# A change to a kernel

A Trainium2 kernel in raw Bass. Each change is traced through the code before it is run; then its result is given, and at the end why.

## The inputs

From the reference program:

~~~python
kernel_name = 'mk_conv_attn_hybrid_d2_conv_nchw128_r2_04ec46'
~~~

The reference program's inputs, by name, type and shape:

~~~text
x: float32 [8, 64, 32, 32]
L0_conv_offset_w: float32 [18, 64, 3, 3]
L0_conv_offset_b: float32 [18]
L0_conv_weight: float32 [64, 64, 3, 3]
L0_conv_bias: float32 [64]
L1_attn_w_q: float32 [1024, 64]
L1_attn_w_k: float32 [1024, 64]
L1_attn_w_v: float32 [1024, 64]
L1_attn_w_o: float32 [64, 1024]
L1_ffn_sigma: float32 [16]
L1_ffn_phi: float32 [2048, 16]
L1_ffn_M_u: float32 [4, 3, 64, 64]
L1_ffn_M_phi_plus: float32 [4, 16, 64, 64]
L1_ffn_M_phi_minus: float32 [4, 16, 64, 64]
L1_ffn_log_weights: float32 [4]
L1_ffn_gumbel: float32 [4]
~~~

## The kernel

This version passes the check below. Parts that the changes do not touch are left out, as marked.

~~~python
from contextlib import ExitStack
import numpy as np
import concourse.bass as bass
from concourse import mybir
F32 = mybir.dt.float32
BF16 = mybir.dt.bfloat16
F32R = mybir.dt.float32r
I32 = mybir.dt.int32
ALU = mybir.AluOpType
ACT = mybir.ActivationFunctionType
AX = mybir.AxisListType
P = 128
B, C, H, W = 8, 64, 32, 32
S = H * W
# ... lines 15 to 18 left out
PIX = HP * HP
NCH = -(-PIX // P)
FRONT = HP + 1
HEADS, E = 16, 64
# ... lines 23 to 25 left out
HB = 512
# ... lines 27 to 31 left out
    def __init__(self, eng, sem, base=0):
        self.eng, self.sem, self.base, self.n = eng, sem, base, 0
# ... lines 34 to 37 left out
def wait_apart(eng, sem, value, apart):
    eng.wait_ge(sem, value)
    eng.sem_inc(apart, 1)
def open_memory(nc, ctx, stage):
    def sb(name, shape, dt=F32):
        return ctx.enter_context(nc.sbuf_tensor(f"{stage}_{name}", shape, dt))
    def ps(name, shape, dt=F32):
        return ctx.enter_context(nc.psum_tensor(f"{stage}_{name}", shape, dt))
    def sem(name):
        return ctx.enter_context(nc.semaphore(f"{stage}_{name}"))
    return sb, ps, sem
def offsets_stage(nc, m, d):
    with ExitStack() as ctx:
        sb, ps, sem = open_memory(nc, ctx, "offsets")
# ... lines 52 to 73 left out
        psO = ps("psO", [P, 2, HB])
        psP = ps("psP", [P, 3, HB])
        psT = ps("psT", [P, HB])
        psA = ps("psA", [P, HB])
# ... lines 78 to 97 left out
        with nc.Block() as block:
            @block.vector
            def _(dve):
# ... lines 101 to 103 left out
                dve.sem_inc(s_pixps, 3)
                dve.sem_inc(s_loop, 1)
                dve.sem_inc(s_offread, 1)
                dve.sem_inc(s_offS, 1)
                dve.sem_inc(s_pixT, 3)
        with nc.Block() as block:
            @block.sync
            def _(sp):
# ... lines 112 to 127 left out
                with sp.Fori(0, G) as g:
                    sp.wait_ge(s_pixT, 3 * g + 3 + 3)
                    for corner in range(4):
                        shift = HP * (corner // 2) + corner % 2
                        rows = d.table[FRONT - shift:FRONT - shift + B * PIX].rearrange(
                            "(g b r) k c -> g b r k c", b=2, r=PIX)
                        for b in range(2):
                            full = (NCH - 1) * P
                            sp.dma_start(
                                rows[g, b, 0:full, corner, :].rearrange("(n p) c -> p n c", p=P),
                                pixT[:, 0:NCH - 1, 64 * b:64 * b + 64]).then_inc(s_table, 16)
                            sp.dma_start(rows[g, b, full:PIX, corner, :],
                                         pixT[0:PIX - full, NCH - 1, 64 * b:64 * b + 64]).then_inc(s_table, 16)
                    sp.wait_ge(s_table, 256 * g + 256)
                    sp.sem_inc(s_loop, 1)
                sp.wait_ge(s_const, 64)
            @block.vector
            def _(dve):
                do = Chain(dve, s_dve)
                dve.wait_ge(s_x, 16 * G)
                for g in range(G):
                    for h in range(2):
                        ins = dve.bn_stats(stats[:, g, h, :], m.X[:, g, h * HB:(h + 1) * HB])
# ... lines 151 to 155 left out
                dve.sem_inc(s_mv, 1)
                dve.wait_ge(s_avg, 1)
                do(dve.tensor_copy(mean[:, :], psA[:, 0:G]))
                do(dve.tensor_tensor(dev[:, :], mv[:, :, 0], mean[:, :], ALU.subtract))
                do(dve.tensor_tensor(dev[:, :], dev[:, :], dev[:, :], ALU.mult))
                do(dve.tensor_tensor(var[:, :], mv[:, :, 1], dev[:, :], ALU.add))
                dve.sem_inc(s_sq, 1)
                dve.wait_ge(s_avg, 2)
                do(dve.tensor_scalar(var[:, :], psA[:, G:2 * G], GN_EPS, None, ALU.add))
                dve.sem_inc(s_sq, 1)
# ... lines 166 to 169 left out
                with dve.Fori(0, G) as g:
                    step = Chain(dve, s_dve, g * N + do.n)
                    dve.wait_ge(s_pixps, 3 * g + 3)
                    dve.tensor_scalar(xpad[:, 1:H + 1, 1:W + 1], m.X[:, g, :].rearrange("p (h w) -> p h w", h=H),
                                      mean[:, bass.ds(g, 1)], rstd[:, bass.ds(g, 1)], ALU.subtract,
# ... lines 175 to 179 left out
                    dve.sem_inc(s_offread, 1)
# ... lines 181 to 186 left out
                    step(dve.tensor_tensor(f_, f_, ab_, ALU.subtract))
                    step(dve.tensor_scalar(f_, f_, float(H - 1), None, ALU.min))
                    step(dve.tensor_tensor(far_, a_, f_, ALU.subtract))
# ... lines 190 to 207 left out
            def _(pe):
# ... lines 209 to 214 left out
                with pe.Fori(0, G) as g:
                    pe.wait_ge(s_xpad, g + 1)
                    pe.wait_ge(s_offS, g + 1)
                    for half in range(2):
                        for tap in range(K2):
                            r, c = H // 2 * half + tap // 3, tap % 3
                            ins = pe.matmul(psO[0:36, half, :], offw[:, tap, :], xpad[:, r:r + H // 2, c:c + W],
# ... lines 222 to 239 left out
            def _(act):
# ... lines 241 to 243 left out
                with act.Fori(0, G) as g:
# ... lines 245 to 248 left out
                    for k, w, n in ((0, 4, P), (1, 4, P), (2, 1, P), (2, 1, PIX - (NCH - 1) * P)):
# ... lines 250 to 254 left out
                        ins = act.activation(pixT[0:n, first:first + w, :].rearrange("p a b -> p (a b)"),
                                             psP[0:n, k, (first % 4) * P:(first % 4 + w) * P], ACT.Copy)
                        if k < 2 or n < P:
                            ins.then_inc(s_pixT, 1)
def deform_stage(nc, m, d):
    with ExitStack() as ctx:
        sb, ps, sem = open_memory(nc, ctx, "deform")
# ... lines 262 to 264 left out
        half = sb("half", [P, K2, 2, C])
# ... lines 266 to 268 left out
        psT = ps("psT", [P, 2, 2, HB])
        psR = ps("psR", [P, 2, HB])
# ... lines 271 to 307 left out
        with nc.Block() as block:
            @block.vector
            def _(dve):
# ... lines 311 to 315 left out
                dve.sem_inc(s_st, 16)
                dve.sem_inc(s_xtst, 16)
                dve.sem_inc(s_gfree[0], 1)
                dve.sem_inc(s_gfree[1], 1)
                dve.sem_inc(s_smpT, 2)
                dve.sem_inc(s_evac, 2)
                dve.sem_inc(s_res, 2)
                dve.sem_inc(s_out, 2)
        with nc.Block() as block:
# ... lines 325 to 359 left out
            def _(dve):
# ... lines 361 to 363 left out
                dve.tensor_tensor(ws[:, 1, :, :], wf[:, :, :], ws[:, 0, :, :].bitcast(F32), ALU.subtract).then_inc(s_wh, 1)
                N = 8
                with dve.Fori(0, G) as g:
                    with dve.Fori(0, NT) as t:
                        for r in range(2):
# ... lines 369 to 374 left out
                            step(dve.tensor_tensor(half[:, :, :, :].rearrange("p k q c -> p k (q c)"),
                                                   gat[:, r, :, 0:2, :].rearrange("p k q c -> p k (q c)"),
                                                   gat[:, r, :, 2:4, :].rearrange("p k q c -> p k (q c)"), ALU.add))
                            dve.sem_inc(s_gfree[r], 1)
                            dve.wait_ge(s_smpT, 2 * it + r + 1)
                            dve.tensor_tensor(smp[:, r, :].rearrange("p (k c) -> p k c", k=K2), half[:, :, 0, :],
                                              half[:, :, 1, :], ALU.add).then_inc(s_smp, 1)
# ... lines 382 to 387 left out
                        dve.sem_inc(s_apart, 1)
# ... lines 389 to 392 left out
                        dve.sem_inc(s_var, 1)
                        dve.wait_ge(s_std, it + 1)
                        step(dve.reciprocal(rstd[:, :], std[:, :]))
                        for r in range(2):
                            ins = dve.tensor_scalar(xn[:, r, :], m.T[:, 2 * g + (r + 1), t, :], mv[:, r, 0:1], rstd[:, r:r + 1],
                                                    ALU.subtract, ALU.mult)
# ... lines 399 to 403 left out
                        dve.tensor_tensor(xt[:, :, C + 1:P], xn[:, :, 1:C], xt[:, :, 1:C].bitcast(F32),
                                          ALU.subtract).then_inc(s_xtl, 1)
                        dve.wait_ge(s_xh, it + 1)
                        dve.tensor_tensor(xT[C:P, :, :], psX[0:C, :, :], xT[0:C, :, :].bitcast(F32),
                                          ALU.subtract).then_inc(s_xT, 1)
# ... lines 409 to 434 left out
            def _(act):
                with act.Fori(0, G) as g:
                    with act.Fori(0, NT) as t:
                        it = g * NT + t
                        act.wait_ge(s_res, 2 * it + 2)
                        act.activation(xs[:, :], m.X[:, g, bass.ds(t * P, P)], ACT.Copy).then_inc(s_xs, 1)
                        for r in range(2):
                            n = it * 2 + r
                            act.wait_ge(s_smpT, n + 3)
                            act.wait_ge(s_res, n + 1)
                            act.activation(smpT[:, r, 0:4, :].rearrange("p k n -> p (k n)"), psT[:, r, 0, :], ACT.Copy)
                            act.activation(smpT[0:C, r, 4, :], psT[0:C, r, 1, 0:P], ACT.Copy).then_inc(s_evac, 1)
                        for r in range(2):
                            n = it * 2 + r
                            act.wait_ge(s_res, n + 3)
                            act.activation(m.T[:, g * 2 + (r + 1), t, :], psR[:, r, 0:C], ACT.Copy).then_inc(s_out, 1)
                        act.wait_ge(s_var, it + 1)
                        act.activation(std[:, :], var[:, :], ACT.Sqrt).then_inc(s_std, 1)
# ... lines 453 to 472 stand in the diff
        [(3, NS - 1, u) for units in UNITS[1] for u in units if u[0] in ("max", "row")]
N_BODY, N_AHEAD = len(ORDER), len(AHEAD)
assert N_BODY % SLOTS == 0
BY_ACT = ("S", "row")
def reads_before(units, n, by_act):
    return sum((u[0] in BY_ACT) == by_act for _, _, u in units[:n])
ACT_AHEAD, DVE_AHEAD = reads_before(AHEAD, N_AHEAD, True), reads_before(AHEAD, N_AHEAD, False)
ACT_BODY, DVE_BODY = reads_before(ORDER, N_BODY, True), reads_before(ORDER, N_BODY, False)
def columns(step):
    tiles = STEPS[step]
    if len(tiles) == 1:
        width = S - P * tiles[0]
        lead = HB - width // 2 if width > HB else 0
        return lead, [(tiles[0], P * tiles[0], lead, lead + width)]
    if tiles[0] > tiles[1]:
        return P, [(tiles[0], S - 2 * P, 0, 2 * P), (tiles[1], P * tiles[1], 2 * P, 2 * P + S - P * tiles[1])]
    first = S - P * tiles[0]
    return 0, [(tiles[0], P * tiles[0], 0, first), (tiles[1], P * tiles[1], first, first + S - P * tiles[1])]
def by_bank(first, end):
    return [(max(first, c), min(end, c + HB)) for c in range(0, S, HB) if max(first, c) < min(end, c + HB)]
def widths(step):
    return sum(S - P * j for j in STEPS[step])
def places(kind):
    return [i for i, (_, _, u) in enumerate(ORDER) if u[0] == kind]
def attention_stage(nc, m, d):
    NIT = B * HEADS // BODY_HEADS
    CB = HEADS // BODY_HEADS
    poff, pstep, ptot = {}, [], 0
    for tiles in STEPS:
        if tiles[0] % 4 == 3:
            ptot += P
        pstep.append(ptot)
        for j in tiles:
            poff[j] = ptot
            ptot += S - P * j
    with ExitStack() as ctx:
        sb, ps, sem = open_memory(nc, ctx, "attention")
        xb = sb("xb", [P, 2, S], F32R)
        wt = sb("wt", [P, 2, 2, 4, P], F32R)
        xt = sb("xt", [P, NT, P], F32R)
        wo = sb("wo", [P, HEADS, E + 1])
        cosT = sb("cosT", [P, S])
        sinT = sb("sinT", [P, S])
        KA = sb("KA", [P, 4, S], F32R)
        QA = sb("QA", [P, 4, S], F32R)
        KB = sb("KB", [P, 4, S], F32R)
        QB = sb("QB", [P, 4, S], F32R)
# ... lines 520 to 525 stand in the diff
        yT = sb("yT", [P, 2, S])
        scaled = sb("scaled", [P, 2, NT, C])
        mx = sb("mx", [P, 2, NT])
        mx_b = sb("mx_b", [P, 2, NT, 2], BF16)
        rec = sb("rec", [P, NT])
        identb = sb("identb", [P, P], BF16)
        mask_f = sb("mask_f", [P, 2, P])
        mask_b = sb("mask_b", [P, 2, P], BF16)
        wvd = yT[0:C, :, :].rearrange("p a (h n) -> p (a h) n", n=P)
        wv = tA[0:C, :, :].rearrange("p a (h n) -> p (a h) n", n=C)
        wod = tB[0:C, :, :].rearrange("p a (h n) -> p (a h) n", n=C)
        pss = ps("pss", [P, SLOTS, S])
        psY = ps("psY", [P, S])
        s_const = sem("const")
        s_init = sem("init")
        s_zero = sem("zero")
        s_ones = sem("ones")
        s_apart = sem("apart")
        s_in = [sem("in0"), sem("in1")]
        s_full = sem("full")
        s_act = sem("act")
        s_dve = sem("dve")
        s_wv = sem("wv")
        s_diff = sem("diff")
        s_wvo = sem("wvo")
        s_xt = [sem("xt0"), sem("xt1")]
        s_pv = sem("pv")
        s_lo = sem("lo")
# ... lines 554 to 561 stand in the diff
        s_y = sem("y")
        with nc.Block() as block:
            @block.sync
            def _(sp):
                sp.dma_start(wv[:, :, :], d.wv).then_inc(s_wv, 16)
                sp.dma_start(wod[:, :, :], d.wo).then_inc(s_wv, 16)
                sp.dma_start(cosT[:, :], d.cos).then_inc(s_const, 16)
                sp.dma_start(sinT[:, :], d.sin).then_inc(s_const, 16)
                sp.dma_start(mask_f[:, :, :], d.masks).then_inc(s_const, 16)
                sp.wait_ge(s_wv, 32)
                sp.wait_ge(s_const, 48)
            @block.tensor
            def _(pe):
                pe.wait_ge(s_diff, 3)
                for h in range(HEADS):
                    ins = pe.matmul(pss[:, 0, C * h:C * h + C], wvd[:, h, :], wod[:, h, :], start=True, stop=True)
                ins.then_inc(s_wvo, 1)
            @block.scalar
            def _(act):
                act.wait_ge(s_init, 2)
                act.wait_ge(s_wvo, 1)
                act.activation(wo[:, :, 0:E], pss[:, 0, :].rearrange("p (h e) -> p h e", h=HEADS), ACT.Copy).then_inc(s_wvo, 1)
            @block.gpsimd
            def _(pool):
                pool.memset(wo[:, :, :], 0.0).then_inc(s_init, 1)
                pool.wait_ge(s_init, 1)
                pool.memset(wo[0:1, :, E:E + 1], 1.0).then_inc(s_init, 1)
# ... lines 589 to 594 left out
            def _(dve):
# ... lines 596 to 598 left out
                for n in range(2):
                    dve.tensor_tensor(wvd[:, :, C * n + 1:C * n + C], wv[:, :, 1:C],
                                      wv[:, :, 0:1].to_broadcast([C, HEADS, C - 1]), ALU.subtract).then_inc(s_diff, 1)
                for t in (QB, KB):
                    dve.memset(t[E:P, 0:4:2, :].bitcast(F32), 0.0)
                    dve.memset(t[0:E, 1:4:2, :].bitcast(F32), 0.0).then_inc(s_zero, 1)
                dve.wait_ge(s_zero, 2)
                dve.memset(KB[E:E + 2, 0:4:2, :].bitcast(F32), 1.0)
                dve.memset(KB[0:2, 1:4:2, :].bitcast(F32), 1.0).then_inc(s_zero, 1)
                dve.tensor_copy(identb[:, :], m.ident[:, :]).then_inc(s_zero, 1)
                dve.wait_ge(s_const, 48)
                dve.tensor_copy(mask_b[:, :, :], mask_f[:, :, :]).then_inc(s_zero, 1)
                dve.sem_inc(s_lo, 2 + NS)
                dve.sem_inc(s_sum, 2)
                dve.sem_inc(s_H, 2)
                dve.sem_inc(s_T, 2)
        with nc.Block() as block:
            @block.sync
            def _(sp):
                def load(r, image, pair):
# ... lines 619 to 631 stand in the diff
                load(0, 0, 0)
# ... lines 633 to 640 stand in the diff
                with sp.Fori(0, B) as b:
# ... lines 642 to 649 stand in the diff
                    for half in range(2):
                        sp.wait_ge(s_pv, BODY_HEADS * NS * CB * b + (BODY_HEADS * NS * CB + NS - 2 + 2 * half))
# ... lines 652 to 658 stand in the diff
            def _(pe):
                def unit(h, u, slot, it, head=None):
                    kind = u[0]
                    out = pss[:, slot, :]
                    nh = (h + 1) % BODY_HEADS
                    pp = 1 - h // 2
# ... lines 665 to 671 stand in the diff
                                for p0, p1 in by_bank(c0, c1):
                                    pe.matmul(out[:, p0:p1], kt[:, h, P * kt_:P * kt_ + P],
                                              qt[:, h, q0 + p0 - c0:q0 + p1 - c0], start=(a == 0), stop=(a == 1))
                            d0 = c0 + P * kt_ - q0
                            ins = pe.matmul(out[:, d0:d0 + P], identb[:, :], mask_b[:, 1, :], start=False, stop=True,
# ... lines 677 to 684 stand in the diff
                            for p0, p1 in by_bank(first, first + width):
                                p1 = max(p1, p0 + 2 * P)
                                pe.matmul(out[:, p0:p1], QA[:, nh, i * P:(i + 1) * P], KA[:, nh, p0 - first:p1 - first],
                                          start=True, stop=True)
                            first += width
                            ins = pe.matmul(out[:, first - P:first], identb[:, :], mask_b[:, 0, :],
                                            start=False, stop=True, skip_group_check=True)
                    elif kind == "row":
                        pe.wait_ge(s_mx, 2 * BODY_HEADS * it + 2 * h + 4)
                        for i in range(NT):
                            ins = pe.matmul(out[0:2, i * P:(i + 1) * P], mx_b[:, nh % 2, i, :], identb[:, :],
                                            start=True, stop=True)
                    elif kind == "rope":
                        w, c = divmod(u[1], 2)
                        if u[1] == 0:
                            pe.wait_ge(s_in[pp], 32 * (it + 1 + h // 2))
                        for a in range(2):
                            for part in range(2):
                                ins = pe.matmul(out[:, a * HB:(a + 1) * HB], wt[:, pp, part, 2 * (1 - w) + a, :],
                                                xb[:, pp, c * HB:(c + 1) * HB], start=(part == 0), stop=(part == 1))
                    elif kind == "out":
                        project(out, (h - 1) % 2, BODY_HEADS * it + h + 1, head)
                        return
                    ins.then_inc(s_full, 1)
                def project(out, buffer, count, head):
                    pe.wait_ge(s_y, count)
                    for t in range(NT):
                        ins = pe.matmul(out[:, t * P:t * P + E + 1], yT[:, buffer, t * P:(t + 1) * P], wo[:, head, :],
                                        start=True, stop=True)
                    ins.then_inc(s_full, 1)
                keys = [kt_ for tiles in STEPS for kt_ in tiles]
                last_key = [kt_ for kt_ in keys if kt_ < 4][-1], keys[-1]
                def pv(it, h, j, b=None):
                    pe.wait_ge(s_lo, BODY_HEADS * NS * it + NS * h + j + 3 + NS)
                    if j == 0 and (h >= 0):
                        pe.wait_ge(s_y, BODY_HEADS * it + h + 1)
                    if h == 0 and STEPS[j][0] in (0, 4):
                        pe.wait_ge(s_xt[STEPS[j][0] // 4], 16 * b + 16)
                    for kt_ in STEPS[j]:
                        q = poff[kt_] - P * kt_
                        for a, (cols, pr) in enumerate(((P, probs_h), (C, probs_l))):
                            for c0, c1 in by_bank(P * kt_, S):
                                c0 = min(c0, c1 - 2 * P)
                                ins = pe.matmul(psY[0:cols, c0:c1], xt[:, kt_, 0:cols], pr[:, q + c0:q + c1],
                                                start=(a == 0 and j == 0),
                                                stop=(a == 1 and kt_ == last_key[c1 // HB - 1]),
                                                skip_group_check=True)
                    ins.then_inc(s_pv, 1)
                def pv_due(it, n, place, b):
                    h, j, _ = ORDER[n]
                    if (j, place) in PV_AT:
                        step = PV_AT[j, place]
                        pv(it, h - (step < 0), step % NS, b)
                for n, (h, _, u) in enumerate(AHEAD):
                    if n >= SLOTS:
                        by_act = AHEAD[n - SLOTS][2][0] in BY_ACT
                        pe.wait_ge(s_act if by_act else s_dve, reads_before(AHEAD, n - SLOTS, by_act) + 1)
                    unit(h, u, n % SLOTS, -1)
                    if u == ("rope", 3):
                        pe.wait_ge(s_xt[0], 16)
                        pe.wait_ge(s_xt[1], 16)
                        for j in range(NS - PV_LAG):
                            pv(0, -1, j)
                with pe.Fori(0, B) as b:
                    with pe.Fori(0, CB) as c:
                        it = b * CB + c
                        for n, (h, j, u) in enumerate(ORDER):
                            pv_due(it, n, "before" if u[0] == "S" else None, b)
# ... lines 753 to 760 left out
                            unit(h, u, (N_AHEAD + n) % SLOTS, it, (BODY_HEADS * c + HEADS - 1) % HEADS if h == 0 else BODY_HEADS * c + (h - 1))
                            pv_due(it, n, "after" if u[0] == "S" else None, b)
                            pv_due(it, n, "end" if n + 1 == N_BODY or ORDER[n + 1][2][0] == "S" else None, b)
                for j in range(NS - PV_LAG, NS):
                    pv(NIT, -1, j)
                pe.wait_ge(s_act, NIT * ACT_BODY + ACT_AHEAD)
                pe.wait_ge(s_dve, NIT * DVE_BODY + DVE_AHEAD)
                project(pss[:, 0, :], 1, BODY_HEADS * NIT + 1, HEADS - 1)
            @block.scalar
            def _(act):
                def leave(it, h):
                    act.wait_ge(s_pv, BODY_HEADS * NS * it + NS * h + 2 * NS)
                    act.activation(yT[:, h % 2, :], psY[:, :], ACT.Copy).then_inc(s_y, 1)
                def unit(h, u, slot, n, it):
                    nh = (h + 1) % BODY_HEADS
                    if u[0] == "S":
                        j = u[1]
                        width = widths(j)
                        lead, _ = columns(j)
                        act.wait_ge(s_full, n + 1)
                        act.wait_ge(s_lo, BODY_HEADS * NS * it + NS * h + j + 1 + NS)
                        act.activation(probs[:, j % 2, 0:width], pss[:, slot, lead:lead + width], ACT.Exp,
                                       scale=float(E) ** -0.5)
                        act.wait_ge(s_pv, BODY_HEADS * NS * it + NS * h + j + 1)
                        act.activation(probs_h[:, pstep[j]:pstep[j] + width], pss[:, slot, lead:lead + width], ACT.Exp,
                                       scale=float(E) ** -0.5).then_inc(s_act, 1)
                    if u[0] == "row":
# ... lines 788 to 803 stand in the diff
                        unit(h, u, (N_AHEAD + n) % SLOTS, it * N_BODY + (N_AHEAD + n), it)
# ... lines 805 to 811 stand in the diff
                def scale_out(slot, buffer, before):
                    out = pss[:, slot, :].rearrange("p (t c) -> p t c", t=NT)
                    dve.reciprocal(rec[:, :], out[:, :, E]).then_inc(s_rec, 1)
                    wait_apart(dve, s_T, before + 1, s_apart)
                    dve.wait_ge(s_rec, before + 1)
                    dve.tensor_tensor(scaled[:, buffer, :, :], out[:, :, 0:E],
                                      rec[:, :].unsqueeze(2).to_broadcast([P, NT, E]), ALU.mult).then_inc(s_dve, 1)
                def unit(h, u, slot, n, R, before=None):
                    nh = (h + 1) % BODY_HEADS
                    if u[0] not in BY_ACT:
                        dve.wait_ge(s_full, n + 1)
                    if u[0] == "max":
                        first = 0
                        for i in u[1:]:
                            ins = dve.tensor_reduce(mx[:, nh % 2, i:i + 1], pss[:, slot, first:first + (i + 1) * P], AX.X,
# ... lines 827 to 829 left out
                    if u[0] == "rope":
                        r = u[1]
                        cols = slice((r % 2) * HB, (r % 2 + 1) * HB)
                        dve.wait_ge(s_sum, R + r + 1)
                        dve.tensor_tensor(tA[:, r % 2, :], pss[:, slot, 0:HB], cosT[:, cols], ALU.mult)
                        dve.tensor_tensor(tB[:, r % 2, :], pss[:, slot, HB:2 * HB], sinT[:, cols],
                                          ALU.mult).then_inc(s_dve, 1)
                    if u[0] == "out":
                        scale_out(slot, h % 2, before)
                def split_maxima(h, seen, before):
                    nh = (h + 1) % BODY_HEADS
                    dve.wait_ge(s_dve, seen)
                    dve.tensor_copy(mx_b[:, nh % 2, :, 0], mx[:, nh % 2, :]).then_inc(s_mx, 1)
                    dve.wait_ge(s_mx, before + 1)
                    dve.tensor_tensor(mx_b[:, nh % 2, :, 1], mx[:, nh % 2, :], mx_b[:, nh % 2, :, 0],
                                      ALU.subtract).then_inc(s_mx, 1)
                for n, (h, _, u) in enumerate(AHEAD):
# ... lines 847 to 849 left out
                with dve.Fori(0, B) as b:
                    with dve.Fori(0, CB) as c:
                        it = b * CB + c
                        for n, (h, j, u) in enumerate(ORDER):
                            unit(h, u, (N_AHEAD + n) % SLOTS, it * N_BODY + (N_AHEAD + n), 8 * it + (4 if h < 2 else 8),
                                 BODY_HEADS * it + h)
                            if u == LAST_MAX[h % 2]:
                                split_maxima(h, it * DVE_BODY + (DVE_AHEAD + MAX_READ[h]), 2 * BODY_HEADS * it + 2 * h + 2)
                            if n + 1 == N_BODY or ORDER[n + 1][2][0] == "S":
                                at = reads_before(ORDER, ORDER.index((h, j, ("S", j))), True) + 1
                                dve.wait_ge(s_act, it * ACT_BODY + (ACT_AHEAD + at))
                                cols = slice(pstep[j], pstep[j] + widths(j))
                                dve.tensor_tensor(probs_l[:, cols], probs[:, j % 2, 0:widths(j)],
                                                  probs_h[:, cols].bitcast(F32), ALU.subtract).then_inc(s_lo, 1)
                dve.wait_ge(s_full, N_AHEAD + N_BODY * NIT + 1)
                scale_out(0, 0, BODY_HEADS * NIT)
            @block.gpsimd
            def _(pool):
# ... lines 868 to 891 stand in the diff
                    wait_apart(pool, s_T, before + 2, s_apart)
                    wait_apart(pool, s_dve, read, s_apart)
# ... lines 894 to 907 stand in the diff
                add_out(NIT * DVE_BODY + (DVE_AHEAD + 1), 0, B, BODY_HEADS * NIT)
def after(h, kind, by_act, back=0):
    n = [i for i, (hh, _, u) in enumerate(ORDER) if hh == h % BODY_HEADS and u[0] == kind][-1]
    return reads_before(ORDER, n + 1, by_act) - ((ACT_BODY if by_act else DVE_BODY) if h < 0 else 0)
ROW_READ = [after(h - 1, "row", True) for h in range(BODY_HEADS)]
MAX_READ = [after(h, "max", False) for h in range(BODY_HEADS)]
SEGMENTS = [(0, 64, 3), (64, 128, 2), (128, 256, 1), (256, 512, 0)]
LN_AT = 8
PHI = HB + 2 * P
def spectral_stage(nc, m, d):
    with ExitStack() as ctx:
        sb, ps, sem = open_memory(nc, ctx, "spectral")
        mix = sb("mix", [P, KF, NSC, 2, 2, C], F32R)
        mixu = sb("mixu", [P, 2, NSC, 3, P])
        sig = sb("sig", [P, KF])
# ... lines 923 to 943 left out
        def norm(dve, g, count):
# ... lines 945 to 949 left out
            dve.sem_inc(s_apart, 1)
# ... lines 951 to 955 left out
            dve.sem_inc(s_var, 1)
            dve.wait_ge(s_std, count + 1)
            step(dve.reciprocal(rstd[:, :, :], std[:, :, :]))
            for t in range(NT):
                for b in range(2):
                    ins = dve.tensor_scalar(un[:, t, b, :], m.T[:, 2 * g + (1 + b), t, :], mv[:, t, b, 0:1],
                                            rstd[:, t, b:b + 1], ALU.subtract, ALU.mult)
# ... lines 963 to 966 left out
        with ExitStack() as pre:
# ... lines 968 to 985 left out
            with nc.Block() as block:
                @block.sync
                def _(sp):
# ... lines 989 to 992 left out
                    for h in range(2):
                        rows = slice(C * h, C * h + C)
                        sp.dma_start(mp[rows], d.mpp).then_inc(s_w, 16)
                        sp.dma_start(mm[rows], d.mpm).then_inc(s_w, 16)
                        sp.dma_start(mu[rows], d.mu).then_inc(s_w, 16)
# ... lines 998 to 1004 left out
                def _(pool):
# ... lines 1006 to 1008 left out
                    for n in range(2 * NSC):
                        i, odd = divmod(n, 2)
                        if n >= 2:
                            pool.wait_ge(s_cum, n - 1)
                        pool.tensor_tensor(part[:, odd], mp[:, i], mm[:, i], ALU.subtract if odd else ALU.add).then_inc(s_part, 1)
                @block.scalar
                def _(act):
# ... lines 1016 to 1022 left out
                    for n in range(2 * NSC):
                        i, odd = divmod(n, 2)
                        act.wait_ge(s_cum, n + 1)
                        act.activation(mix[:, :, i, odd, 0, :], cum[:, odd], ACT.Copy).then_inc(s_mh, 1)
                @block.vector
                def _(dve):
# ... lines 1029 to 1032 left out
                    dve.tensor_tensor(phis[:, 1, :], phif[:, :], phis[:, 0, :].bitcast(F32), ALU.subtract).then_inc(s_phi, 1)
# ... lines 1034 to 1037 left out
                    do(dve.tensor_scalar(lw[:, :], lw[:, :], top[:, 0:1], None, ALU.subtract))
                    dve.sem_inc(s_ex, 1)
# ... lines 1040 to 1046 left out
                    for i in range(NSC):
                        do(dve.tensor_tensor(hard[:, i:i + 1], eq[:, i:i + 1], open_[:, :], ALU.mult))
                        do(dve.tensor_tensor(open_[:, :], open_[:, :], hard[:, i:i + 1], ALU.subtract))
                    do(dve.tensor_tensor(w[:, :], hard[:, :], soft[:, :], ALU.subtract))
# ... lines 1051 to 1053 left out
                    def lower(n):
                        i, odd = divmod(n, 2)
                        dve.wait_ge(s_mh, n + 1)
                        do(dve.tensor_tensor(mix[:, :, i, odd, 1, :], cum[:, odd], mix[:, :, i, odd, 0, :].bitcast(F32),
                                             ALU.subtract))
                    for n in range(2 * NSC):
                        i, odd = divmod(n, 2)
# ... lines 1061 to 1066 left out
                        if odd:
# ... lines 1068 to 1072 left out
                            for h in range(2):
                                rows = slice(C * h, C * h + C)
                                ins = dve.tensor_copy(mixu[rows, h, i, :, 0:C], cumu[rows])
                            do(ins)
                        if n:
                            lower(n - 1)
                    lower(2 * NSC - 1)
# ... lines 1080 to 1082 left out
        up = sb("up", [P, 2, 2, 4, P], F32R)
        tz = sb("tz", [P, 2, 2, 2, P + HB + 1], F32R)
        eo = sb("eo", [P, 2, 2, 2, 2, HB], F32R)
        low = sb("low", [C, 4 * HB])
        fin = sb("fin", [C, 2, HB, 2])
        acc = ps("acc", [P, 4 * HB])
        psE = ps("psE", [P, 4, HB])
# ... lines 1090 to 1094 left out
        s_up = sem("up")
# ... lines 1096 to 1100 left out
        s_low = sem("low")
# ... lines 1102 to 1104 left out
        def segment(c, rows=slice(0, P)):
            lo, hi, _ = SEGMENTS[c]
            return acc[rows, 4 * lo:4 * hi].rearrange("p (a n) -> p a n", a=4)
        with nc.Block() as block:
# ... lines 1109 to 1113 left out
            def _(dve):
                dve.memset(uT[:, 0:2], 0.0).then_inc(s_zero, 1)
                dve.sem_inc(s_full, 8)
                dve.sem_inc(s_lo, 4)
                dve.sem_inc(s_mix, 2)
                dve.sem_inc(s_fin, 1)
                dve.sem_inc(s_out, 16)
        with nc.Block() as block:
            @block.sync
            def _(sp):
                with sp.Fori(0, G) as g:
                    for k in range(KF):
                        sp.wait_ge(s_full, 64 * g + 4 * k + 4)
                        for part in range(2):
                            for odd in range(2):
                                at = ((part * KF + k) * 2 + odd) * PHI + (0 if odd else 1)
                                n = P + HB + odd
# ... lines 1131 to 1144 left out
            def _(pe):
                with pe.Fori(0, G) as g:
                    def conv(k):
                        pe.wait_ge(s_tz[k % 2], 64 * KF // 2 * g + 64 * (k // 2) + 64)
                        for e in range(4):
                            odd, p = e // 2, e % 2
                            pe.wait_ge(s_lo, 64 * g + 4 * k + e + 1)
                            src = p if not odd else 1 - p
                            off = P + (1 if odd and p == 1 else 0)
                            for n, (x, y) in enumerate(((0, 0), (0, 1), (1, 0))):
                                for a in range(4):
                                    first = min(P * a, HB - 2 * P)
                                    lag = off + first - P * a
                                    ins = pe.matmul(psE[:, e, first:HB], up[:, x, src, a, :],
                                                    tz[:, k % 2, y, odd, lag:lag + HB - first],
                                                    start=(n == 0 and a == 0), stop=(n == 2 and a == 3))
                            ins.then_inc(s_full, 1)
                    def mix_in(k):
                        pe.wait_ge(s_lo, 64 * g + 4 * k + 8)
                        for odd in range(2):
                            for c, (lo, hi, scales) in enumerate(SEGMENTS):
                                for p in ((slice(0, 2),) if hi - lo <= P else (slice(0, 1), slice(1, 2))):
# ... lines 1167 to 1185 left out
                    for c, (lo, hi, scales) in enumerate(SEGMENTS):
# ... lines 1187 to 1195 left out
                    for c, (lo, hi, scales) in enumerate(SEGMENTS):
                        for p in range(2):
                            for b in range(2):
                                for t in range(lo // C, hi // C):
                                    pe.matmul(segment(c, slice(0, C))[:, 2 * p + b, C * t - lo:C * t - lo + C],
# ... lines 1201 to 1210 left out
            def _(act):
                with act.Fori(0, G) as g:
                    act.wait_ge(s_uTps, g + 1)
                    act.activation(uT[:, 2:2 + S], psE[:, 0:2, :].rearrange("p a n -> p (a n)"), ACT.Copy).then_inc(s_uT, 1)
                    act.wait_ge(s_upps, g + 1)
                    act.activation(up[:, 0, :, :, :].rearrange("p a b n -> p (a b n)"),
                                   psE[:, 2:4, :].rearrange("p a n -> p (a n)"), ACT.Copy).then_inc(s_up, 1)
                    for k in range(KF):
                        act.wait_ge(s_mix, KF * g + k + 1)
                        for e in range(4):
                            act.wait_ge(s_full, 64 * g + 4 * k + e + 9)
                            for b in range(2):
                                rows = slice(C * b, C * b + C)
                                ins = act.activation(eo[rows, k % 2, e // 2, e % 2, b, :], psE[rows, e, :], ACT.Copy,
                                                     scale=sig[rows, k:k + 1])
# ... lines 1226 to 1229 left out
                    act.activation(low[:, :], acc[C:P, :], ACT.Copy).then_inc(s_low, 1)
            @block.vector
            def _(dve):
                with dve.Fori(0, G) as g:
                    dve.wait_ge(s_up, g + 1)
                    dve.tensor_tensor(up[:, 1, :, :, :].rearrange("p a b n -> p (a b n)"),
                                      psE[:, 2:4, :].rearrange("p a n -> p (a n)"),
                                      up[:, 0, :, :, :].rearrange("p a b n -> p (a b n)").bitcast(F32),
                                      ALU.subtract).then_inc(s_upl, 1)
                    for k in range(KF):
                        for e in range(4):
                            dve.wait_ge(s_hi, 64 * g + 4 * k + e + 1)
                            for b in range(2):
                                rows, other = slice(C * b, C * b + C), slice(C * (1 - b), C * (1 - b) + C)
                                ins = dve.scalar_tensor_tensor(
                                    out=eo[other, k % 2, e // 2, e % 2, b, :], in0=psE[rows, e, :], scalar=sig[rows, k:k + 1],
                                    in1=eo[rows, k % 2, e // 2, e % 2, b, :].bitcast(F32), op0=ALU.mult, op1=ALU.subtract)
# ... lines 1247 to 1249 left out
                    dve.wait_ge(s_low, g + 1)
                    dve.wait_ge(s_out, 16 * g + 16)
                    for c, (lo, hi, _) in enumerate(SEGMENTS):
                        ins = dve.tensor_tensor(
                            fin[:, :, lo:hi, :].rearrange("c b n a -> c a b n"),
                            segment(c, slice(0, C)).rearrange("p (a b) n -> p a b n", a=2),
                            low[:, 4 * lo:4 * hi].rearrange("p (a b n) -> p a b n", a=2, b=2), ALU.add)
                    ins.then_inc(s_fin, 1)
def program(nc, a, out):
# ... lines 1259 to 1267 left out
    d.table = nc.dram_tensor("table", (FRONT + B * PIX, 4, C), F32).ap()
# ... lines 1269 to 1274 left out
        sb, ps, sem = open_memory(nc, ctx, "kept")
# ... lines 1276 to 1286 left out
def constants():
# ... lines 1288 to 1296 left out
    angle = np.power(10000.0, 2.0 * np.arange(E // 2) / E).astype(f)
# ... lines 1298 to 1300 left out
    feat = np.arange(P) % E
# ... lines 1302 to 1313 left out
def layouts(i):
# ... lines 1315 to 1320 left out
    phi = i["L1_ffn_phi"][:S].reshape(HB, 2, KF).transpose(2, 1, 0)
    return dict(
# ... lines 1323 to 1328 left out
        wv=t(wv.reshape(HEADS, E, C).transpose(1, 0, 2)),
        wo=t(i["L1_attn_w_o"].T.reshape(HEADS, E, C).transpose(1, 0, 2)),
# ... lines 1331 to 1345 left out
~~~

## The check

Each version is built for the chip and then run in the instruction-level simulator with its race detector on. The run must end, and the outputs must be finite and agree with the reference within bounds. A version can fail by a data race, a semaphore race, a deadlock, NaN or inf, wrong values, a read of memory that it has not written, or a refusal by the build. The simulator fills memory that was never written with NaN and refuses most reads of bytes that still belong to an earlier tile.

## Change 1, to the kernel above

~~~diff
--- before.py
+++ after.py
@@ -453,20 +453,21 @@
                         act.wait_ge(s_xnT, it + 1)
                         act.wait_ge(s_st, 16 * it + 16)
                         act.activation(xT[0:C, :, :], psX[0:C, :, :], ACT.Copy).then_inc(s_xh, 1)
-STEPS = [(0,), (2,), (3,), (1,), (4, 5), (7, 6)]
+STEPS = [(0,), (7, 6), (1,), (3,), (2,), (4, 5)]
 NS = len(STEPS)
 UNITS = {
-    0: [[("rope", 0)], [("rope", 1), ("max", 5)], [("max", 7), ("rope", 2)], [("rope", 3), ("max", 4, 1), ("max", 0, 6)],
-        [("max", 3, 2)], [("out",), ("row",)]],
-    1: [[("max", 1, 5)], [("max", 7), ("max", 4, 2)], [("max", 3, 0)], [("max", 6)], [("out",), ("row",)], []],
+    0: [[("max", 0, 6), ("rope", 0), ("max", 5, 1), ("rope", 1)], [("rope", 2)], [("max", 3, 2)], [("rope", 3), ("max", 4)],
+        [("max", 7)], [("out",), ("row",)]],
+    1: [[("max", 4, 2)], [("max", 3, 1), ("max", 7)], [], [("max", 5, 0)], [("max", 6)], [("out",), ("row",)]],
 }
 LAST_MAX = [[u for units in UNITS[h] for u in units if u[0] == "max"][-1] for h in range(2)]
 FIRST_MAX = [[u for units in UNITS[h] for u in units if u[0] == "max"][0] for h in range(2)]
 BODY_HEADS = 4
-UPPER_AT = {1: 0, 2: 1, 3: 2, 4: 3}
+UPPER_AT = {0: 0, 2: 1, 3: 2, 4: 3}
 SLOTS = 3
 PV_LAG = 2
-PV_AT = {(0, "end"): -2, (1, "end"): -1, (3, "before"): 0, (4, "before"): 1, (5, "after"): 2, (5, "end"): 3}
+KQ_COPIES = 16 * (2 * 6 + 2 * 4)
+PV_AT = {(0, "before"): -2, (1, "after"): -1, (2, "end"): 0, (4, "before"): 1, (4, "after"): 2, (5, "end"): 3}
 LEAVE_AT = 1
 ORDER = [(h, j, u) for h in range(BODY_HEADS) for j in range(NS) for u in [("S", j)] + UNITS[h % 2][j]]
 AHEAD = [(2, NS - 1, ("rope", r)) for r in range(4)] + \
@@ -520,6 +521,8 @@
         tA = sb("tA", [P, 2, HB])
         tB = sb("tB", [P, 2, HB])
         qk = sb("qk", [P, 2, HB])
+        nat_h = sb("nat_h", [P, 4, HB], F32R)
+        nat_l = sb("nat_l", [P, 4, HB], F32R)
         probs = sb("probs", [P, 2, S])
         probs_h = sb("probs_h", [P, ptot], F32R)
         probs_l = sb("probs_l", [P, ptot], F32R)
@@ -554,8 +557,8 @@
         s_sum = sem("sum")
         s_H = sem("H")
         s_dup = sem("dup")
-        s_L = sem("L")
         s_low = sem("low")
+        s_ql = sem("ql")
         s_rec = sem("rec")
         s_T = sem("T")
         s_mx = sem("mx")
@@ -619,13 +622,24 @@
                     sp.dma_start(xb[:, r, :].bitcast(F32), d.xn[image]).then_inc(s_in[r], 16)
                     sp.dma_start(wt[:, r, :, :, :].rearrange("p s a n -> p (s a n)").bitcast(F32),
                                  d.wsplit[pair].rearrange("p s n -> p (s n)")).then_inc(s_in[r], 16)
-                def copy(pp, w, done):
-                    sp.wait_ge(s_H, done)
+                def copy(pp, r, done):
+                    w, c = divmod(r, 2)
+                    cols = slice(c * HB, (c + 1) * HB)
+                    sp.wait_ge(s_H, done + r + 3)
                     for n in range(2):
                         rows, others = slice(E * n, E * n + E), slice(E * (1 - n), E * (1 - n) + E)
-                        src = (KA, QA)[w][rows, 2 * pp + n, :]
-                        dst = KB[rows, 2 * pp + n, :] if w == 0 else QA[others, 2 * pp + n, :]
-                        sp.dma_start(dst.bitcast(F32), src.bitcast(F32)).then_inc(s_dup, 16)
+                        for dst in ((KA[rows, 2 * pp + n, cols], KB[rows, 2 * pp + n, cols]),
+                                    (QA[rows, 2 * pp + n, cols], QA[others, 2 * pp + n, cols]))[w]:
+                            sp.dma_start(dst.bitcast(F32), nat_h[rows, r, :].bitcast(F32)).then_inc(s_dup, 16)
+                    sp.wait_ge(s_low, done + r + 1)
+                    for n in range(2):
+                        rows, others = slice(E * n, E * n + E), slice(E * (1 - n), E * (1 - n) + E)
+                        if w == 0:
+                            sp.dma_start(KA[others, 2 * pp + n, cols].bitcast(F32),
+                                         nat_l[rows, r, :].bitcast(F32)).then_inc(s_dup, 16)
+                        else:
+                            sp.dma_start(QB[rows, 2 * pp + n, cols].bitcast(F32),
+                                         nat_l[rows, r, :].bitcast(F32)).then_inc(s_ql, 16)
                 def tokens(half, image):
                     tiles = slice(4 * half, 4 * half + 4)
                     sp.dma_start(xt[:, tiles, :].bitcast(F32), d.xt[image, :, tiles, :]).then_inc(s_xt[half], 16)
@@ -633,8 +647,8 @@
                 for half in range(2):
                     tokens(half, 0)
                 load(1, 0, 1)
-                for w in range(2):
-                    copy(0, w, 2 * w + 4)
+                for r in range(4):
+                    copy(0, r, 0)
                 sp.wait_ge(s_full, 4)
                 load(0, 0, 2)
                 rope1, rope0 = [i for i, (_, _, u) in enumerate(ORDER) if u == ("rope", 3)]
@@ -642,8 +656,8 @@
                     with sp.Fori(0, CB) as c:
                         it = b * CB + c
                         for pp, last_rope in ((1, rope1), (0, rope0)):
-                            for w in range(2):
-                                copy(pp, w, 8 * it + (4 * (2 - pp) + 2 * w + 4))
+                            for r in range(4):
+                                copy(pp, r, 8 * it + 4 * (2 - pp))
                             sp.wait_ge(s_full, it * N_BODY + (N_AHEAD + last_rope + 1))
                             cc = c + (2 - pp)
                             load(pp, (b + cc // CB) % B, (cc % CB) * 2 + pp)
@@ -652,7 +666,8 @@
                         tokens(half, (b + 1) % B)
                 sp.wait_ge(s_in[0], 32 * NIT + 64)
                 sp.wait_ge(s_in[1], 32 * NIT + 32)
-                sp.wait_ge(s_dup, 64 * (2 * NIT + 1))
+                sp.wait_ge(s_dup, KQ_COPIES * (2 * NIT + 1))
+                sp.wait_ge(s_ql, 64 * (2 * NIT + 1))
                 for half in range(2):
                     sp.wait_ge(s_xt[half], 16 * B + 16)
             @block.tensor
@@ -665,7 +680,8 @@
                     if kind == "S":
                         j = u[1]
                         if j == 0:
-                            pe.wait_ge(s_L, 4 * (2 * it + h // 2) + 4)
+                            pe.wait_ge(s_dup, KQ_COPIES * (2 * it + h // 2) + KQ_COPIES)
+                            pe.wait_ge(s_ql, 64 * (2 * it + h // 2) + 64)
                             pe.wait_ge(s_act, it * ACT_BODY + (ACT_AHEAD + ROW_READ[h]))
                         for kt_, q0, c0, c1 in columns(j)[1]:
                             for a, (kt, qt) in enumerate(((KA, QA), (KB, QB))):
@@ -677,8 +693,7 @@
                                             skip_group_check=True)
                     elif kind == "max":
                         if u == FIRST_MAX[h % 2]:
-                            pe.wait_ge(s_dup, 64 * (2 * it + (h + 1) // 2) + 64)
-                            pe.wait_ge(s_L, 4 * (2 * it + (h + 1) // 2) + 2)
+                            pe.wait_ge(s_dup, KQ_COPIES * (2 * it + (h + 1) // 2) + KQ_COPIES)
                         first = 0
                         for i in u[1:]:
                             width = (i + 1) * P
@@ -788,16 +803,13 @@
                         row = 0 if nh % 2 else E
                         act.wait_ge(s_full, n + 1)
                         act.activation(QB[row:row + 2, nh, :], pss[0:2, slot, :], ACT.Copy, scale=-1.0).then_inc(s_act, 1)
-                def upper(r, R, pp):
-                    w, c = divmod(r, 2)
-                    dst, cols = (KA, QA)[w], slice(c * HB, (c + 1) * HB)
+                def upper(r, R):
                     act.wait_ge(s_sum, R + r + 3)
-                    act.activation(dst[0:E, 2 * pp, cols], qk[0:E, r % 2, :], ACT.Copy)
-                    act.activation(dst[E:P, 2 * pp + 1, cols], qk[E:P, r % 2, :], ACT.Copy).then_inc(s_H, 1)
+                    act.activation(nat_h[:, r, :], qk[:, r % 2, :], ACT.Copy).then_inc(s_H, 1)
                 for n, (h, _, u) in enumerate(AHEAD):
                     if n in (4, 5):
                         for r in (2 * (n - 4), 2 * (n - 4) + 1):
-                            upper(r, 0, 0)
+                            upper(r, 0)
                     unit(h, u, n % SLOTS, n, -1)
                 with act.Fori(0, NIT) as it:
                     for n, (h, j, u) in enumerate(ORDER):
@@ -805,7 +817,7 @@
                         if u[0] == "S" and j == LEAVE_AT:
                             leave(it, h - 1)
                         if (n + 1 == N_BODY or ORDER[n + 1][2][0] == "S") and h % 2 == 0 and j in UPPER_AT:
-                            upper(UPPER_AT[j], 8 * it + (4 if h == 0 else 8), 1 - h // 2)
+                            upper(UPPER_AT[j], 8 * it + (4 if h == 0 else 8))
                 leave(NIT, -1)
             @block.vector
             def _(dve):
@@ -868,24 +880,17 @@
                 def add(r, read, R):
                     pool.wait_ge(s_dve, read)
                     pool.tensor_tensor(qk[:, r % 2, :], tA[:, r % 2, :], tB[:, r % 2, :], ALU.add).then_inc(s_sum, 1)
-                def lower(r, R, pp):
-                    w, c = divmod(r, 2)
-                    cols = slice(c * HB, (c + 1) * HB)
+                def lower(r, R):
                     pool.wait_ge(s_H, R + r + 3)
                     pool.wait_ge(s_sum, R + min(r + 2, 4) + 2)
-                    for n in range(2):
-                        rows, others = slice(E * n, E * n + E), slice(E * (1 - n), E * (1 - n) + E)
-                        slot = 2 * pp + n
-                        dst, up = (KA[others, slot, cols], KA) if w == 0 else (QB[rows, slot, cols], QA)
-                        pool.tensor_tensor(dst, qk[rows, r % 2, :], up[rows, slot, cols].bitcast(F32),
-                                           ALU.subtract).then_inc(s_low, 1)
-                        pool.wait_ge(s_low, 2 * R + 2 * r + n + 1)
-                    pool.sem_inc(s_L, 1)
-                def pair(reads, R, pp):
+                    pool.tensor_tensor(nat_l[:, r, :], qk[:, r % 2, :], nat_h[:, r, :].bitcast(F32),
+                                       ALU.subtract).then_inc(s_low, 1)
+                    pool.wait_ge(s_low, R + r + 1)
+                def pair(reads, R):
                     add(0, reads[0], R)
                     add(1, reads[1], R)
                     for r in range(4):
-                        lower(r, R, pp)
+                        lower(r, R)
                         if r < 2:
                             add(r + 2, reads[r + 2], R)
                 def add_out(read, buffer, image, before):
@@ -894,14 +899,14 @@
                     t = m.T[:, image, :, :].rearrange("p t c -> p (t c)")
                     pool.tensor_tensor(t, t, scaled[:, buffer, :, :].rearrange("p t c -> p (t c)"),
                                        ALU.add).then_inc(s_T, 1)
-                pair(range(1, 5), 0, 0)
+                pair(range(1, 5), 0)
                 ropes, outs = places("rope"), places("out")
                 with pool.Fori(0, B) as b:
                     with pool.Fori(0, CB) as c:
                         it = b * CB + c
                         for k in range(2):
                             reads = [it * DVE_BODY + (DVE_AHEAD + reads_before(ORDER, n, False) + 1) for n in ropes[4 * k:4 * k + 4]]
-                            pair(reads, 8 * it + (4 if k == 0 else 8), 1 - k)
+                            pair(reads, 8 * it + (4 if k == 0 else 8))
                             for h in (2 * k, 2 * k + 1):
                                 add_out(it * DVE_BODY + (DVE_AHEAD + reads_before(ORDER, outs[h], False) + 1), h % 2,
                                         b + (c + CB - 1) // CB if h == 0 else b + 1, BODY_HEADS * it + h)
~~~

### Trace

1. The hunks in order.
- Tables: `STEPS` becomes (0), (7,6), (1), (3), (2), (4,5). `UNITS`, `UPPER_AT` and `PV_AT` are rearranged, and `KQ_COPIES` = 16*(12+8) = 320 is new.
- Buffers: `nat_h` and `nat_l` are added, [P,4,HB] F32R, 8192 bytes per partition each.
- Semaphores: `s_L` goes and `s_ql` arrives.
- sync: `copy` now works per rope chunk r, from `nat_h`/`nat_l` into KA, KB, QA and QB. Its loop calls and final waits change.
- tensor: the S and first-max waits move to `s_dup` and `s_ql`.
- scalar: `upper` writes `nat_h` over all 128 partitions.
- gpsimd: `lower` writes `nat_l`, with one `s_low` increment per chunk.

2. Do the DMA counts agree with the waits? For r=0,1 (w=0) there are 4 high copies and 2 low copies on `s_dup`. For r=2,3 there are 4 on `s_dup` and 2 on `s_ql`. The sums are 12+8 = 20 copies, or 320, and 4 copies, or 64. The waits use exactly full totals. The next pair's DMAs cannot fill the count early, because its ropes follow S(0) of an even head on TensorE, and that unit waits for both totals.

3. Are the contents right? KA gets the high part on its own rows and the low part on the others. QA gets the high part on both halves, KB the high part and QB the low part. QB's maximum rows (row 64 for even heads, 0 for odd) and KB's ones lie outside the DMA rows. The two max operands are KA and QA, both covered by `s_dup`.

4. Can `nat_h` or `nat_l` be overwritten while a DMA reads it? The next pair's `upper(0)` needs `s_sum`, which needs the VectorE rope read, then rope 0's `s_full`, which follows `pe.wait_ge(s_dup, ...)` and `pe.wait_ge(s_ql, ...)` at S(0). The GpSimd read of `nat_h` precedes `s_low`, which precedes the low DMA. This chain holds for pair 0 and for R = 8*it+4 and 8*it+8. Engine operands start at partition 0 and the memory is SBUF, so they are legal.

5. Do the engines lock up? In step 0 of an even head VectorE handles rope 0 and rope 1, and ScalarE's `upper(0)` needs only add(0). add(2) needs lower(0), hence upper(0). upper(1) comes at the end of step 2, upper(2) after step 3, and upper(3) after step 4. add(3) needs upper(1) and rope 3, which is in step 3. Each dependency points backwards. ORDER has 2*(17+13) = 60 units, divisible by 3, and AHEAD remains 10.

6. Do the new max groupings fit? (0,6), (5,1) and (4,2) are 1024 columns each. (5,0) is 896, and its widened piece ends at 1024. (3,1) is 768. Every mask matmul runs before the next tile's `start=True` clears the bank's bits, so finished data stays.

7. Does the probability layout hold? Pads fall before tiles 7 and 3, at 1024..1152 and 2432..2560, and `ptot` is again 4864. Whether those pads are zeroed is in lines left out. `last_key` becomes (2, 5), which are indeed the last keys of the two banks.

8. PV numbering is next. AHEAD issues 4. Afterwards global head H's step j is number 6*(H+1)+j+1. S(j) needs number 6H+j+1, which has been issued in time: step 4 at (0,"before") and step 5 at (1,"after"). `leave` after S(1) needs 6H+6, and TensorE reaches it without waiting for that leave.

9. Who protects `xt` when images change? sync waits for `BODY_HEADS * NS * CB * b + (BODY_HEADS * NS * CB + NS - 2 + 2 * half)`, with 4*6*4 = 96. At b=0 and half 0 this is 100. Image 0's last head is H=15, whose steps 0..5 are numbers 97..102. So 100 means that steps 0..3 are done.
- In the old order those are tiles 0, 2, 3, 1, exactly half 0.
- In the new order they are tiles 0, 7, 6, 1, 3. Tile 2 is step 4, number 101.

`tokens(0, 1)` writes `xt[:, 0:4, :]` once 100 is reached. Number 101 reads `xt[:, 2, ...]` at (0,"before") of the next iteration. It waits for `s_lo`, and `s_y` only at j==0, and sync waits for `s_pv` only up to 100, so nothing makes the DMA wait for that read. That is an unordered write against a read.

10. The other direction uses `if h == 0 and STEPS[j][0] in (0, 4): pe.wait_ge(s_xt[...], 16 * b + 16)`. For b=1, j=0 waits for half 0. Step j=1 is (7,6), whose first entry is 7, so it has no wait. It reads tiles 7 and 6, which are in half 1. The wait for `s_xt[1]` comes only at j=5, with (4,5). `tokens(1, 1)` is issued after number 102, and pv(0, j=1) is number 104. No semaphore joins that DMA's completion to the read. In the old order (4,5) came at j=4, before (7,6), so this one was covered. b=0 is safe through the two AHEAD waits; b=1 to 7 are exposed.

11. Could the build refuse first for space? The printed attention buffers come to 188384 bytes per partition, 16384 of them new. Kept T (nine images) would add 18432 and ident 512, giving 207328, below about 208 KiB. If m.X, 16384 more, is also live in this stage the total is 223712, above it. The kept allocations and their lifetimes are left out, so no refusal is established from the printed lines.

12. Weighing. The `nat_h`/`nat_l` path is ordered by full-count waits and its values are right. The reordered `STEPS` breaks two assumptions of unchanged code: that half 0 of `xt` is finished after four steps, and that (4,5) is the first step to read half 1. Both accesses lack an ordering at the first image change on every schedule. The overwrite of tile 2 comes first. Stale or mixed token values might follow, but the detector should meet the race before any comparison. The forecast is a data race on `xt`, with a space refusal the main alternative.

Verdict before the run: it fails with a data race (chance of passing: 4 in 100).

### Result

The version failed with a data race.

~~~text
RaceCondition: Single-core race (core 0)
WRITE(attention_xt) without proper synchronization with prior op READ(attention_xt) which is PE instruction #2592, but this WRITE is only synchronized with PE instructions through #2590. The current op is SDMA packets on HWDGE queue of SP (qSPDynamicHW) engines 0,1,2,3,4,5,6,7,8,9,10,11,12,13,14,15 (#398 on engine 0).
Prior Instruction I-1344 :  PE Matmult out=[dt.float32@attention_psY_set+512:[[1024, 128], [1, 512]]] in=[dt.float32r@attention_probs_h_set+3456:[[4864, 128], [1, 512]], dt.float32r@attention_xt_set+256:[[1024, 128], [1, 128]]] start_tensor_calc=False stop_tensor_calc=False tile_size=(128, 128) tile_position=(0, 0) 
Current Instruction I-1229 :  SP DMACopy out=[dt.float32@attention_xt_set:[[1024, 128], [1, 512]], R64[SP_bcreg0_lo:SP_bcreg0_hi]] in=[dt.float32@xt_set:R[SP_tmp_1227][[1024, 128], [1, 512]], R64[SP_bcreg0_lo:SP_bcreg0_hi]] queue=qSPDynamicHW mode=Copy oob_is_err=True cce_op=AluOpType.bypass single_packet=False ant_dge_precooked=True  update:S[attention_xt0]+=16
~~~

## Trying a fix

Steps 9 and 10. `I-1229` is `tokens(0, 1)`; `I-1344` reads tile 2 (`attention_xt_set+256`), number 101, but the DMA is released at 100. Half 0 needs 101 and half 1 needs 102, and the `s_xt[1]` wait belongs at step (7,6).

~~~diff
--- before.py
+++ after.py
@@ -663,5 +663,5 @@
                             load(pp, (b + cc // CB) % B, (cc % CB) * 2 + pp)
                     for half in range(2):
-                        sp.wait_ge(s_pv, BODY_HEADS * NS * CB * b + (BODY_HEADS * NS * CB + NS - 2 + 2 * half))
+                        sp.wait_ge(s_pv, BODY_HEADS * NS * CB * b + (BODY_HEADS * NS * CB + NS - 1 + half))
                         tokens(half, (b + 1) % B)
                 sp.wait_ge(s_in[0], 32 * NIT + 64)
@@ -734,5 +734,5 @@
                     if j == 0 and (h >= 0):
                         pe.wait_ge(s_y, BODY_HEADS * it + h + 1)
-                    if h == 0 and STEPS[j][0] in (0, 4):
+                    if h == 0 and STEPS[j][0] in (0, 7):
                         pe.wait_ge(s_xt[STEPS[j][0] // 4], 16 * b + 16)
                     for kt_ in STEPS[j]:
~~~

The waits become 101 and 102 plus 96 per image, after the last reads of tiles 2 and (4,5). The completion waits precede the first reads, at (0) and (7,6). Numbers 101 and 102 are issued by (1,"after"), before the new tokens are needed at (2,"end") and (4,"before"), so no cycle arises; the last total, 774, is reached. No memory is added. The build and image 0 have already passed; a later race or wrong values remain the smaller risk. Chance of passing: 86 in 100.

The patched version passed the check.

The pass confirms the orders of numbers 101 and 102 and the fit in memory; the patched version was not run on a chip. The patch cures the fault without excess order: each wait names its half's last or first step. Half 0's reload gives up its overlap with step 4. "image 0 have already passed" says too much: nothing showed number 102 passing. The `(0, 7)` hunk was not tested alone; both constants still depend on `STEPS`.

## Why change 1 failed

The deciding rule is the code's own count, plus the Trainium skill's architecture page, by which the engines run in parallel and synchronize only through semaphores: the DMA's issuer waits on TensorE's `s_pv`, and that wait was one step short. The old `STEPS` had made both constants right. A chip could be harmed too: new tokens can land under image 0's last head, depending on timing.

The trace in hindsight. The forecast was right, and step 9 decided it. Recounted: 60 units in `ORDER`, `KQ_COPIES` 320, `ptot` 4864, and 188384 bytes for the attention buffers.

Step 10's second fault, the read of tiles 7 and 6 as number 104 without a wait on `s_xt[1]`, follows from the code but was not reported; the patched version removes it. Step 11 rested on left-out kept allocations; the first result settles that doubt, since the version was built and ran. Step 7's pad zeroing rested on left-out lines; the pass of the patched version, with the same `STEPS`, speaks against a fault there in the simulator.

To carry over. When a table that fixes the order of tile reads is permuted, recompute every wait whose constant assumes which step reads a shared buffer half first and which reads it last, for both the overwrite and the reload.
